# A change to a kernel

A Trainium2 kernel in raw Bass. Each change is traced through the code before it is run; then its result is given, and at the end why.

## The inputs

From the reference program:

~~~python
kernel_name = 'mk_flamingo_gated_d1_seqx_r8_158b79'
~~~

The reference program's inputs, by name, type and shape:

~~~text
x: float32 [4, 256, 256]
ctx_512: float32 [4, 256, 64]
g_xattn: float32 [1]
g_ffn: float32 [1]
L0_xattn_W_k: float32 [64, 64]
L0_xattn_b_k: float32 [64]
L0_xattn_ln_gamma: float32 [256]
L0_xattn_ln_beta: float32 [256]
L0_ffn_gate_weight: float32 [16, 256]
L0_ffn_e_score_correction_bias: float32 [16]
L0_ffn_gate_w: float32 [16, 128, 256]
L0_ffn_up_w: float32 [16, 128, 256]
L0_ffn_down_w: float32 [16, 256, 128]
L0_ffn_sh_gate_w: float32 [256, 256]
L0_ffn_sh_up_w: float32 [256, 256]
L0_ffn_sh_down_w: float32 [256, 256]
~~~

## The kernel

This version passes the check below. Parts that the changes do not touch are left out, as marked.

~~~python
from contextlib import ExitStack
import concourse.bass as bass
from concourse import mybir
F32 = mybir.dt.float32
F32R = mybir.dt.float32r
ALU = mybir.AluOpType
ACT = mybir.ActivationFunctionType
AX = mybir.AxisListType
P = 128
B, S, D = 4, 256, 256
CD = 64
E, FE = 16, 128
FS = 256
GROUPS, TOPK_GROUPS, TOPK = 4, 2, 4
ROUTED_SCALE = 2.5
NT = B * S // P
HALF = 4
HTOK = HALF * P
C = D // P
NSH = FS // P
NF = NSH + E
WCOL = 2 * C * P + D
GU = 2 * C * P
SIM_SCALE = float(D) ** -0.5
LN_EPS, SIM_EPS = 1e-5, 1e-6
PEN = float(2.0 ** 127)
OUT_OF_GROUP = -PEN / 2
WEIGHTED_LAST = (NSH, NSH + 1)
V_GAMMA, V_BETA, V_BIAS, V_GATES = 0, S, 2 * S, 2 * S + E
VROW = 2 * S + E + 2
def build(nc, x, ctxw, vecs, route_w, w_packed, out):
    x_v = x.rearrange("(t p) d -> p t d", p=P)
    out_v = out.rearrange("(t p) d -> p t d", p=P)
    w_v = w_packed.rearrange("n p c -> p n c")
    weight_rows = nc.dram_tensor("weight_rows", (2 * E, HTOK), F32, kind="Internal").ap()
    with ExitStack() as ctx:
        def sb(name, shape, dt=F32):
            return ctx.enter_context(nc.sbuf_tensor(name, shape, dt))
        def sem(name):
            return ctx.enter_context(nc.semaphore(name))
        bank = [ctx.enter_context(nc.psum_tensor(f"bank{i}", [P, 512], F32)) for i in range(8)]
        gate_ps, up_ps = bank[0:2], bank[2:4]
        acc_ps = [bank[4:6], bank[6:8]]
        kv_ps, kvT_ps = bank[4], [bank[5], bank[6], bank[5], bank[5]]
        lnT_ps = [bank[0], bank[1], bank[6], bank[7]]
        qT_ps = [bank[2], bank[3], bank[6], bank[7]]
        sim_ps = [bank[0], bank[1], bank[6], bank[7]]
        hT_ps = [bank[2], bank[3], bank[6], bank[7]]
        logitT_ps, logit_ps = [bank[4], bank[6]], [bank[5], bank[7]]
        first_row_ps = bank[6]
        fin_ps = [bank[4], bank[5], bank[0], bank[1]]
        ident = sb("ident", [P, P])
        before = sb("before", [P, GROUPS, GROUPS])
        zeros = sb("zeros", [P, HTOK], F32R)
        half_neg = sb("half_neg", [P, 2])
        vec = sb("vec", [P, VROW])
        gamma, beta = vec[:, V_GAMMA:V_GAMMA + S], vec[:, V_BETA:V_BETA + S]
        gamma_scaled = sb("gamma_scaled", [P, S])
        gates = sb("gates", [P, 2])
        cw = sb("cw", [CD + 1, B * S + CD])
        gw = sb("gw", [P, C, E])
        gw_parts = sb("gw_parts", [P, C, 2 * E], F32R)
        kv = sb("kv", [P, NT, CD])
        kvT = sb("kvT", [CD, B * S])
        xs = sb("xs", [P, NT, D])
        ln = sb("ln", [P, NT, D])
        lnT = sb("lnT", [P, B, C, S])
        qT = sb("qT", [CD, B, S])
        centred = sb("centred", [P, NT, S])
        logit = sb("logit", [P, NT, S])
        prob = sb("prob", [P, NT, S])
        x1 = sb("x1", [P, NT, D])
        hid = ln
        hT_hi = sb("hT_hi", [P, 2, C, HTOK], F32R)
        hT_lo = sb("hT_lo", [P, 2, C, HTOK], F32R)
        stats = sb("stats", [P, 3, NT, 6])
        meanvar = sb("meanvar", [P, 3, NT, 2])
        var_eps = sb("var_eps", [P, 3, NT])
        rstd = sb("rstd", [P, 3, NT])
        shift = sb("shift", [P, HALF])
        neg_max = sb("neg_max", [P, NT])
        exp_sum = sb("exp_sum", [P, NT])
        exp_rec = sb("exp_rec", [P, NT])
        attn_scale = sb("attn_scale", [P, NT])
# ... lines 85 to 109 left out
        act_hi, act_lo = sb("act_hi", [P, 2, HTOK], F32R), sb("act_lo", [P, 2, HTOK], F32R)
        ffnT = sb("ffnT", [P, 2, C, HTOK])
        x_in = [sem(f"x_in{b}") for b in range(B)]
        ctxw_in, vec_in, gw_in = sem("ctxw_in"), sem("vec_in"), sem("gw_in")
        w_in = [sem(f"w_in{i}") for i in range(2)]
        row_in = [sem(f"row_in{i}") for i in range(2)]
        rows_out = [sem(f"rows_out{c}") for c in range(2)]
        out_done = sem("out_done")
        ident_ready, consts_ready = sem("ident_ready"), sem("consts_ready")
        gates_ready, zeros_ready, warm_done = sem("gates_ready"), sem("zeros_ready"), sem("warm_done")
        kv_done, kvT_done = sem("kv_done"), sem("kvT_done")
        kv_ready, kvT_ready = sem("kv_ready"), sem("kvT_ready")
        dve_order = sem("dve_order")
        var_ready, rstd_ready = sem("var_ready"), sem("rstd_ready")
        def per_batch(name):
            return [sem(f"{name}{b}") for b in range(B)]
        ln_ready, lnT_done, lnT_ready = per_batch("ln_ready"), per_batch("lnT_done"), per_batch("lnT_ready")
        qT_done, qT_ready = per_batch("qT_done"), per_batch("qT_ready")
        sim_done, sim_read = per_batch("sim_done"), per_batch("sim_read")
        logits_ready, scale_ready, x1_ready = per_batch("logits_ready"), per_batch("scale_ready"), per_batch("x1_ready")
        max_ready, exp_ready = per_batch("max_ready"), per_batch("exp_ready")
        hid_ready, hT_done = per_batch("hid_ready"), per_batch("hT_done")
        hThi_ready, hTlo_ready = per_batch("hThi_ready"), per_batch("hTlo_ready")
        scaled_ready, gamma_ready, shift_ready = sem("scaled_ready"), sem("gamma_ready"), sem("shift_ready")
        gwhi_ready, gwlo_ready = sem("gwhi_ready"), sem("gwlo_ready")
        logitT_done, logitT_ready = sem("logitT_done"), sem("logitT_ready")
        logit_done, route_logit_ready, score_ready = sem("logit_done"), sem("route_logit_ready"), sem("score_ready")
# ... lines 137 to 145 left out
        def tiles(b):
            return (2 * b, 2 * b + 1)
        def batch_cols(b):
            return slice(b % 2 * S, (b % 2 + 1) * S)
# ... lines 150 to 153 left out
        def each_step(eng, step, between):
            def straight(first, last):
                for k in range(first, last):
                    step(k, k % 2, k)
                    for piece in between.get(k, ()):
                        piece()
            def loop(first, last):
                with eng.Fori(first // 2, last // 2) as j:
                    for s in range(2):
                        step(2 * j + s, s, first)
            straight(0, NF + 2)
            loop(NF + 2, 2 * NF - 2)
            straight(2 * NF - 2, 2 * NF)
        @block.sync
        def _(sp):
            def load_slice(n, par):
                sp.dma_start(w_raw[:, bass.ds(n, 1), :], w_v[:, bass.ds(n, 1), :]).then_inc(w_in[par], 16)
# ... lines 171 to 173 left out
            def write_rows(h):
                sp.wait_ge(blk_ready, h + 1)
                rows = weight_rows[h * E:(h + 1) * E, :].rearrange("(c n) (t q k) -> c q (n t) k", c=2, q=4, k=32)
                for c in range(2):
                    sp.dma_start(rows[c], w_blk[:, h, 32 * c:32 * c + 32]).then_inc(rows_out[c], 16)
            for b in range(B):
                sp.dma_start(xs[:, 2 * b:2 * b + 2, :], x_v[:, 2 * b:2 * b + 2, :]).then_inc(x_in[b], 16)
            ahead = 8
            for n in range(ahead):
                if n >= 2:
                    sp.wait_ge(w_in[n % 2], 16 * (n // 2))
                load_slice(n, n % 2)
            write_rows(0)
            sp.wait_ge(rows_out[0], 16)
# ... lines 188 to 211 left out
        def _(pool):
# ... lines 213 to 224 left out
            def root(layer, b):
                roots[0] += 1
                pool.wait_ge(var_ready, roots[0])
                t = slice(2 * b, 2 * b + 2)
                nc.gpsimd.tensor_tensor(rstd[:, layer, t], var_eps[:, layer, t], half_neg[:], ALU.pow)\
                  .then_inc(rstd_ready, 1)
# ... lines 231 to 234 left out
            def low_gu(k, n, par):
                low(k, n, par, slice(0, GU), hi_gu, lo_gu)
            def low_d(k, n, par):
                low(k, n, par, slice(GU, WCOL), hi_d, lo_d)
# ... lines 239 to 242 left out
                base = 0 if first + 1 < NF else NF
                if first + 1 < 2 * NF:
                    low_d(k + 1, k + (1 - base), 1 - par)
            for b in range(B):
                root(0, b)
            pool.wait_ge(gwhi_ready, 1)
            nc.gpsimd.tensor_tensor(gw_parts[:, :, E:2 * E], gw[:], gw_parts[:, :, 0:E].bitcast(F32), ALU.subtract)\
              .then_inc(gwlo_ready, 1)
            low_gu(0, 0, 0)
            root(1, 0)
            root(1, 1)
            pool.wait_ge(scaled_ready, 1)
            nc.gpsimd.tensor_tensor(x1[:, 3, :], prob[:, 3, :], xs[:, 3, :], ALU.add).then_inc(x1_ready[1], 1)
            root(2, 0)
            root(2, 1)
            pool.wait_ge(hid_ready[1], 2)
# ... lines 259 to 261 left out
            each_step(pool, step, {2: [lambda: root(1, 3)], 8: [lambda: root(2, 2)], 10: [lambda: root(2, 3)]})
        @block.scalar
        def _(act):
            act.dma_start(cw[:], ctxw).then_inc(ctxw_in, 16)
            act.dma_start(vec[:], vecs.partition_broadcast(P).rearrange("p o v -> p (o v)")).then_inc(vec_in, 16)
            act.dma_start(gw[:], route_w.rearrange("(c p) e -> p c e", p=P)).then_inc(gw_in, 16)
            def high(n, par, cols, done):
                nc.scalar.copy(w_hi[:, par, cols], w_raw[:, bass.ds(n, 1), cols].rearrange("p o c -> p (o c)"))\
                  .then_inc(done, 1)
            def high_gu(k, n, par, landed, free=True):
                if landed is not None:
                    act.wait_ge(w_in[par], landed)
                if free:
                    act.wait_ge(up_done, k - 1)
                high(n, par, slice(0, GU), hi_gu)
            def high_d(k, n, par, free=True):
                if free:
                    act.wait_ge(down_done, k - 1)
                high(n, par, slice(GU, WCOL), hi_d)
            def kvT_copy(b):
                act.wait_ge(kvT_done, b + 1)
                nc.scalar.copy(kvT[:, b * S:(b + 1) * S], kvT_ps[b][0:CD, batch_cols(b)]).then_inc(kvT_ready, 1)
            def kv_copy(h):
                act.wait_ge(kv_done, h + 1)
                nc.scalar.copy(kv[:, HALF * h:HALF * h + HALF, :].rearrange("p t d -> p (t d)"),
                               kv_ps[:, 0:HALF * CD]).then_inc(kv_ready, 1)
            def ln_copy(b):
                act.wait_ge(lnT_done[b], 1)
                nc.scalar.copy(lnT[:, b, :, :].rearrange("p c t -> p (c t)"), lnT_ps[b][:, :])\
                  .then_inc(lnT_ready[b], 1)
            def q_copy(b):
                act.wait_ge(qT_done[b], 1)
                nc.scalar.copy(qT[:, b, :], qT_ps[b][0:CD, 0:S]).then_inc(qT_ready[b], 1)
            def softmax_exp(b):
                act.wait_ge(max_ready[b], 1)
                for t in tiles(b):
                    nc.scalar.activation(prob[:, t, :], logit[:, t, :], ACT.Exp, bias=neg_max[:, t:t + 1],
                                         accum_out=exp_sum[:, t:t + 1]).then_inc(exp_ready[b], 1)
# ... lines 300 to 327 left out
            table_change = {6: lambda: (softmax_exp(2), softmax_exp(3)), 15: lambda: logit_exp(1)}
            kv_copy(0)
            kvT_copy(0)
            kvT_copy(1)
            act.wait_ge(vec_in, 16)
            nc.scalar.activation(gates[:], vec[:, V_GATES:V_GATES + 2], ACT.Tanh).then_inc(gates_ready, 1)
            nc.scalar.activation(gamma_scaled[:], gamma, ACT.Copy, scale=SIM_SCALE).then_inc(gamma_ready, 1)
            act.wait_ge(gw_in, 16)
            nc.scalar.copy(gw_parts[:, :, 0:E], gw[:]).then_inc(gwhi_ready, 1)
            ln_copy(0)
            ln_copy(1)
            q_copy(0)
            high_gu(0, 0, 0, 16, False)
            kv_copy(1)
            q_copy(1)
            kvT_copy(2)
            act.wait_ge(shift_ready, 1)
            for t in range(HALF, NT):
                nc.scalar.activation(ln[:, t, :], xs[:, t, :], ACT.Identity, scale=rstd[:, 0, t:t + 1],
                                     bias=shift[:, t - HALF:t - HALF + 1]).then_inc(ln_ready[t // 2], 1)
            softmax_exp(0)
            kvT_copy(3)
            ln_copy(2)
            ln_copy(3)
            softmax_exp(1)
            q_copy(2)
            q_copy(3)
            act.wait_ge(scale_ready[1], 1)
            nc.scalar.activation(prob[:, 3, :], prob[:, 3, :], ACT.Copy, scale=attn_scale[:, 3:4])\
              .then_inc(scaled_ready, 1)
            high_d(0, 0, 0, False)
            high_gu(1, 1, 1, 16, False)
            hidden_high(0)
# ... lines 361 to 371 left out
        def _(dve):
            order = [0]
            def mark(ins):
                order[0] += 1
                ins.then_inc(dve_order, 1)
                return order[0]
            def link(ins):
                dve.wait_ge(dve_order, mark(ins))
            def mean_var(layer, b, source, scale2, eps):
                marks = [mark(nc.vector.bn_stats(stats[:, layer, t, :], source(t))) for t in tiles(b)]
                for t, stats_done in zip(tiles(b), marks):
                    dve.wait_ge(dve_order, stats_done)
                    ins = nc.vector.bn_aggr(meanvar[:, layer, t, :], stats[:, layer, t, :])
                link(ins)
                ts = slice(2 * b, 2 * b + 2)
                nc.vector.tensor_scalar(var_eps[:, layer, ts], meanvar[:, layer, ts, 1], scale2, eps,
                                        ALU.mult, ALU.add).then_inc(var_ready, 1)
            def normalise(layer, b, n_root, source, dst, ready):
                dve.wait_ge(rstd_ready, n_root)
                for t in tiles(b):
                    nc.vector.tensor_scalar(dst[:, t, :], source[:, t, :], meanvar[:, layer, t, 0:1],
                                            rstd[:, layer, t:t + 1], ALU.subtract, ALU.mult).then_inc(ready[b], 1)
            def x_stats(b):
                dve.wait_ge(x_in[b], 16)
                mean_var(0, b, lambda t: xs[:, t, :], 1.0, LN_EPS)
            def sim_of(b, t):
                return sim_ps[b][:, (t % 2) * S:(t % 2 + 1) * S]
            def sim_stats(b):
                dve.wait_ge(sim_done[b], 1)
                mean_var(1, b, lambda t: sim_of(b, t), SIM_SCALE ** 2, SIM_EPS)
            def sim_centre(b):
                for t in tiles(b):
                    nc.vector.scalar_tensor_tensor(centred[:, t, :], sim_of(b, t), meanvar[:, 1, t, 0:1], gamma_scaled[:],
                                                   ALU.subtract, ALU.mult).then_inc(sim_read[b], 1)
            def sim_logits(b, n_root):
                dve.wait_ge(rstd_ready, n_root)
                dve.wait_ge(sim_read[b], 2)
                for t in tiles(b):
                    ins = nc.vector.scalar_tensor_tensor(logit[:, t, :], centred[:, t, :], rstd[:, 1, t:t + 1], beta,
                                                         ALU.mult, ALU.add)
                link(ins)
                ts = slice(2 * b, 2 * b + 2)
                nc.vector.tensor_reduce(neg_max[:, ts], logit[:, ts, :], AX.X, ALU.max, negate=True)\
                  .then_inc(max_ready[b], 1)
            def attention_scale(b):
                ts = slice(2 * b, 2 * b + 2)
                dve.wait_ge(exp_ready[b], 2)
                link(nc.vector.reciprocal(exp_rec[:, ts], exp_sum[:, ts]))
                nc.vector.tensor_scalar(attn_scale[:, ts], exp_rec[:, ts], gates[:, 0:1], None, ALU.mult)\
                  .then_inc(scale_ready[b], 1)
            def residual(b, ts=None):
                dve.wait_ge(scale_ready[b], 1)
                for t in ts or tiles(b):
                    nc.vector.scalar_tensor_tensor(x1[:, t, :], prob[:, t, :], attn_scale[:, t:t + 1], xs[:, t, :],
                                                   ALU.mult, ALU.add).then_inc(x1_ready[b], 1)
            def x1_stats(b):
                dve.wait_ge(x1_ready[b], 2)
                mean_var(2, b, lambda t: x1[:, t, :], 1.0, LN_EPS)
            def hidden_low(b):
                dve.wait_ge(hThi_ready[b], 1)
                cols = slice(b % 2 * S, (b % 2 + 1) * S)
                nc.vector.tensor_tensor(hT_lo[:, b // 2, :, cols], hT_ps[b][:, :].rearrange("p (c t) -> p c t", c=C),
                                        hT_hi[:, b // 2, :, cols].bitcast(F32), ALU.subtract)\
                  .then_inc(hTlo_ready[b], 1)
# ... lines 436 to 474 left out
            def add_logits(h):
                dve.wait_ge(logit_done, h + 1)
                both = logit_ps[h][:, 0:HALF * 2 * E].rearrange("p (t r e) -> p t e r", r=2, e=E)
                nc.vector.tensor_reduce(route_logit[:, h, :, :], both, AX.X, ALU.add).then_inc(route_logit_ready, 1)
            def score_groups(h):
                dve.wait_ge(score_ready, h + 1)
                bias = vec[:, V_BIAS:V_BIAS + E].unsqueeze(1).to_broadcast([P, HALF, E])
                link(nc.vector.tensor_scalar(inv_score[:, h], inv_score[:, h], 1.0, None, ALU.add))
                link(nc.vector.reciprocal(score[:, HALF * h:HALF * h + HALF, :], inv_score[:, h]))
                link(nc.vector.tensor_tensor(choice[:], score[:, HALF * h:HALF * h + HALF, :], bias, ALU.add))
                nc.vector.tensor_tensor(pairs[:, :, 0:3], member[:, :, 0:3], member[:, :, 1:4], ALU.add)
                nc.vector.tensor_tensor(pairs[:, :, 3:5], member[:, :, 0:2], member[:, :, 2:4], ALU.add)
                link(nc.vector.tensor_tensor(pairs[:, :, 5:6], member[:, :, 0:1], member[:, :, 3:4], ALU.add))
                link(nc.vector.tensor_reduce(gscore[:].rearrange("p t g -> p (t g)"), pairs[:], AX.X, ALU.max))
# ... lines 489 to 531 left out
                nc.vector.scalar_tensor_tensor(own, fin_ps[b][:, :], gates[:, 1:2], own, ALU.mult, ALU.add)\
                  .then_inc(res_ready, 1)
            nc.vector.memset(zeros[:].bitcast(F32), 0.0).then_inc(zeros_ready, 1)
            x_stats(0)
            x_stats(1)
            normalise(0, 0, 1, xs, ln, ln_ready)
            normalise(0, 1, 2, xs, ln, ln_ready)
            x_stats(2)
            x_stats(3)
            dve.wait_ge(gamma_ready, 1)
            sim_stats(0)
            dve.wait_ge(rstd_ready, 4)
            nc.vector.scalar_tensor_tensor(shift[:], meanvar[:, 0, HALF:NT, 0], -1.0, rstd[:, 0, HALF:NT],
                                           ALU.mult, ALU.mult).then_inc(shift_ready, 1)
            sim_centre(0)
            sim_logits(0, 5)
            sim_stats(1)
            sim_centre(1)
            sim_logits(1, 6)
            dve.wait_ge(gates_ready, 1)
            attention_scale(0)
            residual(0)
            attention_scale(1)
            x1_stats(0)
            residual(1, (2,))
            x1_stats(1)
            normalise(2, 0, 7, x1, hid, hid_ready)
            normalise(2, 1, 8, x1, hid, hid_ready)
            hidden_low(0)
            hidden_low(1)
            sim_stats(2)
            sim_centre(2)
            dve.wait_ge(consts_ready, 2 + 2 * GROUPS - 1)
            add_logits(0)
            score_groups(0)
            each_step(dve, step, {
                0: [rank_groups, mask_groups],
                1: [lambda: pick_experts(0)],
                2: [lambda: sim_stats(3), lambda: sim_centre(3)],
                4: [lambda: sim_logits(2, 9)],
                5: [lambda: sim_logits(3, 10)],
                7: [lambda: attention_scale(2), lambda: residual(2)],
                8: [lambda: x1_stats(2)],
                9: [lambda: attention_scale(3), lambda: residual(3)],
                10: [lambda: x1_stats(3)],
                11: [lambda: normalise(2, 2, 11, x1, hid, hid_ready), lambda: normalise(2, 3, 12, x1, hid, hid_ready)],
                12: [lambda: hidden_low(2), lambda: hidden_low(3)],
                14: [lambda: add_logits(1)],
                15: [lambda: score_groups(1), rank_groups],
# ... lines 581 to 588 left out
            result(3)
        @block.tensor
        def _(pe):
            wk = cw[:, B * S:B * S + CD]
            def project(h):
                for t in range(HALF):
                    positions = slice((HALF * h + t) * P, (HALF * h + t + 1) * P)
                    last = nc.tensor.matmul(kv_ps[:, t * CD:(t + 1) * CD], cw[:, positions], wk,
                                            start=True, stop=True)
                last.then_inc(kv_done, 1)
            def project_transposed(b):
                nc.tensor.matmul(kvT_ps[b][0:CD, batch_cols(b)], wk, cw[:, b * S:(b + 1) * S], start=True, stop=True)\
                  .then_inc(kvT_done, 1)
            def transposes(b, dst, source, ready, done):
                for i, t in enumerate(tiles(b)):
                    pe.wait_ge(ready[b], i + 1)
                    for c in range(C):
                        last = nc.tensor.transpose(dst[b][:, c * S + i * P:c * S + (i + 1) * P],
                                                   source[:, t, c * P:(c + 1) * P], ident[:])
                last.then_inc(done[b], 1)
            def query(b):
                pe.wait_ge(lnT_ready[b], 1)
                pe.wait_ge(kv_ready, b // 2 + 1)
                for c in range(C):
                    last = nc.tensor.matmul(qT_ps[b][0:CD, 0:S], kv[:, 2 * b + c, :], lnT[:, b, c, :],
                                            start=(c == 0), stop=(c == C - 1))
                last.then_inc(qT_done[b], 1)
            def similarity(b):
                pe.wait_ge(qT_ready[b], 1)
                pe.wait_ge(kvT_ready, b + 1)
                for i in range(2):
                    last = nc.tensor.matmul(sim_ps[b][:, i * S:(i + 1) * S], qT[:, b, i * P:(i + 1) * P],
                                            kvT[:, b * S:(b + 1) * S], start=True, stop=True)
                last.then_inc(sim_done[b], 1)
            def hidden(b):
                pe.wait_ge(sim_read[b], 2)
                transposes(b, hT_ps, hid, hid_ready, hT_done)
            def route(h):
                for b in (2 * h, 2 * h + 1):
                    pe.wait_ge(hThi_ready[b], 1)
                pe.wait_ge(gwlo_ready, 1)
                pe.wait_ge(kv_ready, 2)
                pe.wait_ge(kvT_ready, B)
                if h == 1:
                    pe.wait_ge(hTlo_ready[2], 1)
# ... lines 634 to 725 left out
            def keep_warm(n, spare):
                for i in range(n):
                    last = nc.tensor.matmul(spare[:, :], zeros[:, 0:P], zeros[:], start=True, stop=True)
                last.then_inc(warm_done, 1)
            pe.wait_ge(zeros_ready, 1)
            keep_warm(10, bank[7])
            pe.wait_ge(ctxw_in, 16)
            project(0)
            project_transposed(0)
            project_transposed(1)
            keep_warm(3, bank[7])
            pe.wait_ge(ident_ready, 2)
            transposes(0, lnT_ps, ln, ln_ready, lnT_done)
            transposes(1, lnT_ps, ln, ln_ready, lnT_done)
            keep_warm(2, bank[7])
            query(0)
            pe.wait_ge(kv_ready, 1)
            project(1)
            similarity(0)
            query(1)
            pe.wait_ge(kvT_ready, 2)
            project_transposed(2)
            similarity(1)
            keep_warm(4, bank[7])
            pe.wait_ge(kvT_ready, 3)
            project_transposed(3)
            for b in (2, 3):
                transposes(b, lnT_ps, ln, ln_ready, lnT_done)
            for b in (2, 3):
                query(b)
            for b in (2, 3):
                similarity(b)
            keep_warm(6, bank[5])
            hidden(0)
            hidden(1)
            first_gate(0)
# ... lines 762 to 771 left out
def kernel(x, ctx_512, g_xattn, g_ffn, L0_xattn_W_k, L0_xattn_b_k, L0_xattn_ln_gamma, L0_xattn_ln_beta,
# ... lines 773 to 777 left out
    def arr(a):
        return np.asarray(a)
# ... lines 780 to 783 left out
        return np.concatenate(parts + [down.transpose(0, 2, 1)], axis=2)
    tokens = B * S
    ctxT = arr(ctx_512).reshape(tokens, CD).T
    ones = np.ones((1, tokens), np.float32)
    wk = np.concatenate([arr(L0_xattn_W_k).T, arr(L0_xattn_b_k).reshape(1, CD)], axis=0)
    sh = slices(arr(L0_ffn_sh_gate_w).reshape(NSH, P, D), arr(L0_ffn_sh_up_w).reshape(NSH, P, D),
                arr(L0_ffn_sh_down_w).reshape(D, NSH, P).transpose(1, 0, 2))
    arrays = {
        "x_in": arr(x).reshape(tokens, D),
        "ctxw_in": np.concatenate([np.concatenate([ctxT, ones], axis=0), wk], axis=1),
        "vecs_in": np.concatenate([arr(a).reshape(-1) for a in (
            L0_xattn_ln_gamma, L0_xattn_ln_beta, L0_ffn_e_score_correction_bias, g_xattn, g_ffn)]).reshape(1, -1),
        "route_in": arr(L0_ffn_gate_weight).T,
# ... lines 797 to 800 left out
    args = [nc.dram_tensor(k, v.shape, F32, kind="ExternalInput").ap() for k, v in arrays.items()]
    out = nc.dram_tensor("out", (tokens, D), F32, kind="ExternalOutput").ap()
# ... lines 803 to 806 left out
~~~

## The check

Each version is built for the chip and then run in the instruction-level simulator with its race detector on. The run must end, and the outputs must be finite and agree with the reference within bounds. A version can fail by a data race, a semaphore race, a deadlock, NaN or inf, wrong values, a read of memory that it has not written, or a refusal by the build. The simulator fills memory that was never written with NaN and refuses most reads of bytes that still belong to an earlier tile.

## Change 1, to the kernel above

~~~diff
--- before.py
+++ after.py
@@ -23,12 +23,13 @@
 GU = 2 * C * P
 SIM_SCALE = float(D) ** -0.5
 LN_EPS, SIM_EPS = 1e-5, 1e-6
+ROW_EPS = SIM_EPS / SIM_SCALE ** 2
 PEN = float(2.0 ** 127)
 OUT_OF_GROUP = -PEN / 2
 WEIGHTED_LAST = (NSH, NSH + 1)
 V_GAMMA, V_BETA, V_BIAS, V_GATES = 0, S, 2 * S, 2 * S + E
 VROW = 2 * S + E + 2
-def build(nc, x, ctxw, vecs, route_w, w_packed, out):
+def build(nc, x, xt, ctxw, vecs, route_w, w_packed, out):
     x_v = x.rearrange("(t p) d -> p t d", p=P)
     out_v = out.rearrange("(t p) d -> p t d", p=P)
     w_v = w_packed.rearrange("n p c -> p n c")
@@ -41,10 +42,10 @@
         bank = [ctx.enter_context(nc.psum_tensor(f"bank{i}", [P, 512], F32)) for i in range(8)]
         gate_ps, up_ps = bank[0:2], bank[2:4]
         acc_ps = [bank[4:6], bank[6:8]]
-        kv_ps, kvT_ps = bank[4], [bank[5], bank[6], bank[5], bank[5]]
-        lnT_ps = [bank[0], bank[1], bank[6], bank[7]]
-        qT_ps = [bank[2], bank[3], bank[6], bank[7]]
-        sim_ps = [bank[0], bank[1], bank[6], bank[7]]
+        kv_ps = bank[4]
+        kvT_ps = [bank[5], bank[3], bank[5], bank[3]]
+        qT_ps = [bank[2], bank[2], bank[2], bank[5]]
+        sim_ps, scaled_ps = [bank[0], bank[1], bank[6], bank[7]], [bank[6], bank[7]]
         hT_ps = [bank[2], bank[3], bank[6], bank[7]]
         logitT_ps, logit_ps = [bank[4], bank[6]], [bank[5], bank[7]]
         first_row_ps = bank[6]
@@ -55,29 +56,30 @@
         half_neg = sb("half_neg", [P, 2])
         vec = sb("vec", [P, VROW])
         gamma, beta = vec[:, V_GAMMA:V_GAMMA + S], vec[:, V_BETA:V_BETA + S]
-        gamma_scaled = sb("gamma_scaled", [P, S])
         gates = sb("gates", [P, 2])
-        cw = sb("cw", [CD + 1, B * S + CD])
+        cw = sb("cw", [CD + 1, CD + B * S])
+        wk_mean = sb("wk_mean", [CD + 1, CD])
+        ctx_sum = sb("ctx_sum", [CD + 1, B])
         gw = sb("gw", [P, C, E])
         gw_parts = sb("gw_parts", [P, C, 2 * E], F32R)
         kv = sb("kv", [P, NT, CD])
         kvT = sb("kvT", [CD, B * S])
+        kvT_gamma = sb("kvT_gamma", [CD, 2 * S])
         xs = sb("xs", [P, NT, D])
-        ln = sb("ln", [P, NT, D])
-        lnT = sb("lnT", [P, B, C, S])
+        xT = sb("xT", [P, B, C, S])
         qT = sb("qT", [CD, B, S])
-        centred = sb("centred", [P, NT, S])
+        scaled = sb("scaled", [P, HALF, S])
         logit = sb("logit", [P, NT, S])
         prob = sb("prob", [P, NT, S])
         x1 = sb("x1", [P, NT, D])
-        hid = ln
+        hid = sb("hid", [P, NT, D])
         hT_hi = sb("hT_hi", [P, 2, C, HTOK], F32R)
         hT_lo = sb("hT_lo", [P, 2, C, HTOK], F32R)
         stats = sb("stats", [P, 3, NT, 6])
         meanvar = sb("meanvar", [P, 3, NT, 2])
         var_eps = sb("var_eps", [P, 3, NT])
         rstd = sb("rstd", [P, 3, NT])
-        shift = sb("shift", [P, HALF])
+        row_eps = sb("row_eps", [P, NT])
         neg_max = sb("neg_max", [P, NT])
         exp_sum = sb("exp_sum", [P, NT])
         exp_rec = sb("exp_rec", [P, NT])
@@ -110,27 +112,28 @@
         act_hi, act_lo = sb("act_hi", [P, 2, HTOK], F32R), sb("act_lo", [P, 2, HTOK], F32R)
         ffnT = sb("ffnT", [P, 2, C, HTOK])
         x_in = [sem(f"x_in{b}") for b in range(B)]
-        ctxw_in, vec_in, gw_in = sem("ctxw_in"), sem("vec_in"), sem("gw_in")
+        xT_in = [sem(f"xT_in{b}") for b in range(B)]
+        ctx0_in, ctx_in, vec_in, gw_in = sem("ctx0_in"), sem("ctx_in"), sem("vec_in"), sem("gw_in")
         w_in = [sem(f"w_in{i}") for i in range(2)]
         row_in = [sem(f"row_in{i}") for i in range(2)]
         rows_out = [sem(f"rows_out{c}") for c in range(2)]
         out_done = sem("out_done")
         ident_ready, consts_ready = sem("ident_ready"), sem("consts_ready")
         gates_ready, zeros_ready, warm_done = sem("gates_ready"), sem("zeros_ready"), sem("warm_done")
+        wk_mean_ready, ctx_sum_ready = sem("wk_mean_ready"), sem("ctx_sum_ready")
         kv_done, kvT_done = sem("kv_done"), sem("kvT_done")
-        kv_ready, kvT_ready = sem("kv_ready"), sem("kvT_ready")
+        kv_ready, kvT_ready, kvT_gamma_ready = sem("kv_ready"), sem("kvT_ready"), sem("kvT_gamma_ready")
         dve_order = sem("dve_order")
         var_ready, rstd_ready = sem("var_ready"), sem("rstd_ready")
         def per_batch(name):
             return [sem(f"{name}{b}") for b in range(B)]
-        ln_ready, lnT_done, lnT_ready = per_batch("ln_ready"), per_batch("lnT_done"), per_batch("lnT_ready")
         qT_done, qT_ready = per_batch("qT_done"), per_batch("qT_ready")
         sim_done, sim_read = per_batch("sim_done"), per_batch("sim_read")
-        logits_ready, scale_ready, x1_ready = per_batch("logits_ready"), per_batch("scale_ready"), per_batch("x1_ready")
+        scaled_done = sem("scaled_done")
+        scale_ready, x1_ready = per_batch("scale_ready"), per_batch("x1_ready")
         max_ready, exp_ready = per_batch("max_ready"), per_batch("exp_ready")
         hid_ready, hT_done = per_batch("hid_ready"), per_batch("hT_done")
         hThi_ready, hTlo_ready = per_batch("hThi_ready"), per_batch("hTlo_ready")
-        scaled_ready, gamma_ready, shift_ready = sem("scaled_ready"), sem("gamma_ready"), sem("shift_ready")
         gwhi_ready, gwlo_ready = sem("gwhi_ready"), sem("gwlo_ready")
         logitT_done, logitT_ready = sem("logitT_done"), sem("logitT_ready")
         logit_done, route_logit_ready, score_ready = sem("logit_done"), sem("route_logit_ready"), sem("score_ready")
@@ -176,12 +179,23 @@
                 rows = weight_rows[h * E:(h + 1) * E, :].rearrange("(c n) (t q k) -> c q (n t) k", c=2, q=4, k=32)
                 for c in range(2):
                     sp.dma_start(rows[c], w_blk[:, h, 32 * c:32 * c + 32]).then_inc(rows_out[c], 16)
-            for b in range(B):
+            def load_x(b):
                 sp.dma_start(xs[:, 2 * b:2 * b + 2, :], x_v[:, 2 * b:2 * b + 2, :]).then_inc(x_in[b], 16)
+            def load_xT(b):
+                sp.dma_start(xT[:, b, :, :].rearrange("p c t -> p (c t)"), xt[b]).then_inc(xT_in[b], 16)
+            load_xT(0)
+            load_x(0)
+            load_xT(1)
+            load_x(1)
+            load_slice(0, 0)
+            load_xT(2)
+            load_xT(3)
+            load_slice(1, 1)
+            load_x(2)
+            load_x(3)
             ahead = 8
-            for n in range(ahead):
-                if n >= 2:
-                    sp.wait_ge(w_in[n % 2], 16 * (n // 2))
+            for n in range(2, ahead):
+                sp.wait_ge(w_in[n % 2], 16 * (n // 2))
                 load_slice(n, n % 2)
             write_rows(0)
             sp.wait_ge(rows_out[0], 16)
@@ -243,16 +257,12 @@
                 base = 0 if first + 1 < NF else NF
                 if first + 1 < 2 * NF:
                     low_d(k + 1, k + (1 - base), 1 - par)
-            for b in range(B):
-                root(0, b)
             pool.wait_ge(gwhi_ready, 1)
             nc.gpsimd.tensor_tensor(gw_parts[:, :, E:2 * E], gw[:], gw_parts[:, :, 0:E].bitcast(F32), ALU.subtract)\
               .then_inc(gwlo_ready, 1)
             low_gu(0, 0, 0)
             root(1, 0)
             root(1, 1)
-            pool.wait_ge(scaled_ready, 1)
-            nc.gpsimd.tensor_tensor(x1[:, 3, :], prob[:, 3, :], xs[:, 3, :], ALU.add).then_inc(x1_ready[1], 1)
             root(2, 0)
             root(2, 1)
             pool.wait_ge(hid_ready[1], 2)
@@ -262,7 +272,9 @@
             each_step(pool, step, {2: [lambda: root(1, 3)], 8: [lambda: root(2, 2)], 10: [lambda: root(2, 3)]})
         @block.scalar
         def _(act):
-            act.dma_start(cw[:], ctxw).then_inc(ctxw_in, 16)
+            first = CD + S
+            act.dma_start(cw[:, 0:first], ctxw[:, 0:first]).then_inc(ctx0_in, 16)
+            act.dma_start(cw[:, first:CD + B * S], ctxw[:, first:CD + B * S]).then_inc(ctx_in, 16)
             act.dma_start(vec[:], vecs.partition_broadcast(P).rearrange("p o v -> p (o v)")).then_inc(vec_in, 16)
             act.dma_start(gw[:], route_w.rearrange("(c p) e -> p c e", p=P)).then_inc(gw_in, 16)
             def high(n, par, cols, done):
@@ -280,15 +292,11 @@
                 high(n, par, slice(GU, WCOL), hi_d)
             def kvT_copy(b):
                 act.wait_ge(kvT_done, b + 1)
-                nc.scalar.copy(kvT[:, b * S:(b + 1) * S], kvT_ps[b][0:CD, batch_cols(b)]).then_inc(kvT_ready, 1)
-            def kv_copy(h):
-                act.wait_ge(kv_done, h + 1)
-                nc.scalar.copy(kv[:, HALF * h:HALF * h + HALF, :].rearrange("p t d -> p (t d)"),
-                               kv_ps[:, 0:HALF * CD]).then_inc(kv_ready, 1)
-            def ln_copy(b):
-                act.wait_ge(lnT_done[b], 1)
-                nc.scalar.copy(lnT[:, b, :, :].rearrange("p c t -> p (c t)"), lnT_ps[b][:, :])\
-                  .then_inc(lnT_ready[b], 1)
+                nc.scalar.copy(kvT[:, b * S:(b + 1) * S], kvT_ps[b][0:CD, 0:S]).then_inc(kvT_ready, 1)
+            def kv_copy(b):
+                act.wait_ge(kv_done, b + 1)
+                nc.scalar.copy(kv[:, 2 * b:2 * b + 2, :].rearrange("p t d -> p (t d)"),
+                               kv_ps[:, 2 * b * CD:2 * (b + 1) * CD]).then_inc(kv_ready, 1)
             def q_copy(b):
                 act.wait_ge(qT_done[b], 1)
                 nc.scalar.copy(qT[:, b, :], qT_ps[b][0:CD, 0:S]).then_inc(qT_ready[b], 1)
@@ -328,33 +336,23 @@
             table_change = {6: lambda: (softmax_exp(2), softmax_exp(3)), 15: lambda: logit_exp(1)}
             kv_copy(0)
             kvT_copy(0)
+            q_copy(0)
+            kv_copy(1)
             kvT_copy(1)
             act.wait_ge(vec_in, 16)
             nc.scalar.activation(gates[:], vec[:, V_GATES:V_GATES + 2], ACT.Tanh).then_inc(gates_ready, 1)
-            nc.scalar.activation(gamma_scaled[:], gamma, ACT.Copy, scale=SIM_SCALE).then_inc(gamma_ready, 1)
+            q_copy(1)
             act.wait_ge(gw_in, 16)
             nc.scalar.copy(gw_parts[:, :, 0:E], gw[:]).then_inc(gwhi_ready, 1)
-            ln_copy(0)
-            ln_copy(1)
-            q_copy(0)
             high_gu(0, 0, 0, 16, False)
-            kv_copy(1)
-            q_copy(1)
+            kv_copy(2)
             kvT_copy(2)
-            act.wait_ge(shift_ready, 1)
-            for t in range(HALF, NT):
-                nc.scalar.activation(ln[:, t, :], xs[:, t, :], ACT.Identity, scale=rstd[:, 0, t:t + 1],
-                                     bias=shift[:, t - HALF:t - HALF + 1]).then_inc(ln_ready[t // 2], 1)
+            kv_copy(3)
+            kvT_copy(3)
             softmax_exp(0)
-            kvT_copy(3)
-            ln_copy(2)
-            ln_copy(3)
-            softmax_exp(1)
             q_copy(2)
             q_copy(3)
-            act.wait_ge(scale_ready[1], 1)
-            nc.scalar.activation(prob[:, 3, :], prob[:, 3, :], ACT.Copy, scale=attn_scale[:, 3:4])\
-              .then_inc(scaled_ready, 1)
+            softmax_exp(1)
             high_d(0, 0, 0, False)
             high_gu(1, 1, 1, 16, False)
             hidden_high(0)
@@ -377,15 +375,20 @@
                 return order[0]
             def link(ins):
                 dve.wait_ge(dve_order, mark(ins))
-            def mean_var(layer, b, source, scale2, eps):
+            def mean_var(layer, b, source):
                 marks = [mark(nc.vector.bn_stats(stats[:, layer, t, :], source(t))) for t in tiles(b)]
                 for t, stats_done in zip(tiles(b), marks):
                     dve.wait_ge(dve_order, stats_done)
                     ins = nc.vector.bn_aggr(meanvar[:, layer, t, :], stats[:, layer, t, :])
                 link(ins)
-                ts = slice(2 * b, 2 * b + 2)
-                nc.vector.tensor_scalar(var_eps[:, layer, ts], meanvar[:, layer, ts, 1], scale2, eps,
-                                        ALU.mult, ALU.add).then_inc(var_ready, 1)
+                return slice(2 * b, 2 * b + 2)
+            def context_sum(b):
+                nc.vector.tensor_reduce(ctx_sum[:, b:b + 1], cw[:, CD + b * S:CD + (b + 1) * S], AX.X, ALU.add)\
+                  .then_inc(ctx_sum_ready, 1)
+            def keys_gamma(b):
+                dve.wait_ge(kvT_ready, b + 1)
+                nc.vector.tensor_tensor(kvT_gamma[:, b * S:(b + 1) * S], kvT[:, b * S:(b + 1) * S],
+                                        gamma[0:CD, :], ALU.mult).then_inc(kvT_gamma_ready, 1)
             def normalise(layer, b, n_root, source, dst, ready):
                 dve.wait_ge(rstd_ready, n_root)
                 for t in tiles(b):
@@ -393,23 +396,36 @@
                                             rstd[:, layer, t:t + 1], ALU.subtract, ALU.mult).then_inc(ready[b], 1)
             def x_stats(b):
                 dve.wait_ge(x_in[b], 16)
-                mean_var(0, b, lambda t: xs[:, t, :], 1.0, LN_EPS)
-            def sim_of(b, t):
-                return sim_ps[b][:, (t % 2) * S:(t % 2 + 1) * S]
+                ts = mean_var(0, b, lambda t: xs[:, t, :])
+                link(nc.vector.tensor_scalar(row_eps[:, ts], meanvar[:, 0, ts, 1], ROW_EPS, ROW_EPS * LN_EPS,
+                                             ALU.mult, ALU.add))
+            def columns(ps, t):
+                return ps[:, (t % 2) * S:(t % 2 + 1) * S]
             def sim_stats(b):
                 dve.wait_ge(sim_done[b], 1)
-                mean_var(1, b, lambda t: sim_of(b, t), SIM_SCALE ** 2, SIM_EPS)
-            def sim_centre(b):
+                ts = mean_var(1, b, lambda t: columns(sim_ps[b], t))
+                nc.vector.tensor_tensor(var_eps[:, 1, ts], meanvar[:, 1, ts, 1], row_eps[:, ts], ALU.add)\
+                  .then_inc(var_ready, 1)
+            def sim_scale(b):
                 for t in tiles(b):
-                    nc.vector.scalar_tensor_tensor(centred[:, t, :], sim_of(b, t), meanvar[:, 1, t, 0:1], gamma_scaled[:],
-                                                   ALU.subtract, ALU.mult).then_inc(sim_read[b], 1)
+                    nc.vector.tensor_tensor(scaled[:, t - HALF, :], columns(sim_ps[b], t), gamma, ALU.mult)\
+                      .then_inc(sim_read[b], 1)
             def sim_logits(b, n_root):
+                if b < 2:
+                    dve.wait_ge(scaled_done, b + 1)
+                else:
+                    dve.wait_ge(sim_read[b], 2)
                 dve.wait_ge(rstd_ready, n_root)
-                dve.wait_ge(sim_read[b], 2)
                 for t in tiles(b):
-                    ins = nc.vector.scalar_tensor_tensor(logit[:, t, :], centred[:, t, :], rstd[:, 1, t:t + 1], beta,
+                    of = columns(scaled_ps[b], t) if b < 2 else scaled[:, t - HALF, :]
+                    ins = nc.vector.scalar_tensor_tensor(logit[:, t, :], of, rstd[:, 1, t:t + 1], beta,
                                                          ALU.mult, ALU.add)
-                link(ins)
+                    if b < 2:
+                        ins.then_inc(sim_read[b], 1)
+                if b < 2:
+                    dve.wait_ge(sim_read[b], 2)
+                else:
+                    link(ins)
                 ts = slice(2 * b, 2 * b + 2)
                 nc.vector.tensor_reduce(neg_max[:, ts], logit[:, ts, :], AX.X, ALU.max, negate=True)\
                   .then_inc(max_ready[b], 1)
@@ -419,14 +435,16 @@
                 link(nc.vector.reciprocal(exp_rec[:, ts], exp_sum[:, ts]))
                 nc.vector.tensor_scalar(attn_scale[:, ts], exp_rec[:, ts], gates[:, 0:1], None, ALU.mult)\
                   .then_inc(scale_ready[b], 1)
-            def residual(b, ts=None):
+            def residual(b):
                 dve.wait_ge(scale_ready[b], 1)
-                for t in ts or tiles(b):
+                for t in tiles(b):
                     nc.vector.scalar_tensor_tensor(x1[:, t, :], prob[:, t, :], attn_scale[:, t:t + 1], xs[:, t, :],
                                                    ALU.mult, ALU.add).then_inc(x1_ready[b], 1)
             def x1_stats(b):
                 dve.wait_ge(x1_ready[b], 2)
-                mean_var(2, b, lambda t: x1[:, t, :], 1.0, LN_EPS)
+                ts = mean_var(2, b, lambda t: x1[:, t, :])
+                nc.vector.tensor_scalar(var_eps[:, 2, ts], meanvar[:, 2, ts, 1], LN_EPS, None, ALU.add)\
+                  .then_inc(var_ready, 1)
             def hidden_low(b):
                 dve.wait_ge(hThi_ready[b], 1)
                 cols = slice(b % 2 * S, (b % 2 + 1) * S)
@@ -532,49 +550,51 @@
                 nc.vector.scalar_tensor_tensor(own, fin_ps[b][:, :], gates[:, 1:2], own, ALU.mult, ALU.add)\
                   .then_inc(res_ready, 1)
             nc.vector.memset(zeros[:].bitcast(F32), 0.0).then_inc(zeros_ready, 1)
+            dve.wait_ge(ctx0_in, 16)
+            nc.vector.tensor_scalar(wk_mean[:], cw[:, 0:CD], -1.0 / S, None, ALU.mult).then_inc(wk_mean_ready, 1)
+            context_sum(0)
+            dve.wait_ge(ctx_in, 16)
+            context_sum(1)
             x_stats(0)
+            dve.wait_ge(vec_in, 16)
+            keys_gamma(0)
+            sim_stats(0)
+            keys_gamma(1)
             x_stats(1)
-            normalise(0, 0, 1, xs, ln, ln_ready)
-            normalise(0, 1, 2, xs, ln, ln_ready)
-            x_stats(2)
-            x_stats(3)
-            dve.wait_ge(gamma_ready, 1)
-            sim_stats(0)
-            dve.wait_ge(rstd_ready, 4)
-            nc.vector.scalar_tensor_tensor(shift[:], meanvar[:, 0, HALF:NT, 0], -1.0, rstd[:, 0, HALF:NT],
-                                           ALU.mult, ALU.mult).then_inc(shift_ready, 1)
-            sim_centre(0)
-            sim_logits(0, 5)
+            context_sum(2)
+            context_sum(3)
+            sim_logits(0, 1)
             sim_stats(1)
-            sim_centre(1)
-            sim_logits(1, 6)
             dve.wait_ge(gates_ready, 1)
             attention_scale(0)
             residual(0)
+            x1_stats(0)
+            sim_logits(1, 2)
+            normalise(2, 0, 3, x1, hid, hid_ready)
             attention_scale(1)
-            x1_stats(0)
-            residual(1, (2,))
+            residual(1)
             x1_stats(1)
-            normalise(2, 0, 7, x1, hid, hid_ready)
-            normalise(2, 1, 8, x1, hid, hid_ready)
             hidden_low(0)
+            normalise(2, 1, 4, x1, hid, hid_ready)
+            x_stats(2)
             hidden_low(1)
             sim_stats(2)
-            sim_centre(2)
+            sim_scale(2)
+            x_stats(3)
             dve.wait_ge(consts_ready, 2 + 2 * GROUPS - 1)
             add_logits(0)
             score_groups(0)
             each_step(dve, step, {
                 0: [rank_groups, mask_groups],
                 1: [lambda: pick_experts(0)],
-                2: [lambda: sim_stats(3), lambda: sim_centre(3)],
-                4: [lambda: sim_logits(2, 9)],
-                5: [lambda: sim_logits(3, 10)],
+                2: [lambda: sim_stats(3), lambda: sim_scale(3)],
+                4: [lambda: sim_logits(2, 5)],
+                5: [lambda: sim_logits(3, 6)],
                 7: [lambda: attention_scale(2), lambda: residual(2)],
                 8: [lambda: x1_stats(2)],
                 9: [lambda: attention_scale(3), lambda: residual(3)],
                 10: [lambda: x1_stats(3)],
-                11: [lambda: normalise(2, 2, 11, x1, hid, hid_ready), lambda: normalise(2, 3, 12, x1, hid, hid_ready)],
+                11: [lambda: normalise(2, 2, 7, x1, hid, hid_ready), lambda: normalise(2, 3, 8, x1, hid, hid_ready)],
                 12: [lambda: hidden_low(2), lambda: hidden_low(3)],
                 14: [lambda: add_logits(1)],
                 15: [lambda: score_groups(1), rank_groups],
@@ -589,16 +609,27 @@
             result(3)
         @block.tensor
         def _(pe):
-            wk = cw[:, B * S:B * S + CD]
-            def project(h):
-                for t in range(HALF):
-                    positions = slice((HALF * h + t) * P, (HALF * h + t + 1) * P)
-                    last = nc.tensor.matmul(kv_ps[:, t * CD:(t + 1) * CD], cw[:, positions], wk,
-                                            start=True, stop=True)
+            wk = cw[:, 0:CD]
+            def context(b):
+                return cw[:, CD + b * S:CD + (b + 1) * S]
+            def project(b):
+                pe.wait_ge(ctx_sum_ready, b + 1)
+                if b >= 1:
+                    pe.wait_ge(kv_ready, b)
+                for t in tiles(b):
+                    own = kv_ps[:, t * CD:(t + 1) * CD]
+                    nc.tensor.matmul(own, context(b)[:, t % 2 * P:(t % 2 + 1) * P], wk, start=True, stop=False,
+                                     skip_group_check=True)
+                    last = nc.tensor.matmul(own, ctx_sum[:, b:b + 1].to_broadcast([CD + 1, P]), wk_mean[:],
+                                            start=False, stop=True, skip_group_check=True)
                 last.then_inc(kv_done, 1)
             def project_transposed(b):
-                nc.tensor.matmul(kvT_ps[b][0:CD, batch_cols(b)], wk, cw[:, b * S:(b + 1) * S], start=True, stop=True)\
-                  .then_inc(kvT_done, 1)
+                if b >= 2:
+                    pe.wait_ge(kvT_ready, b - 1)
+                own = kvT_ps[b][0:CD, 0:S]
+                nc.tensor.matmul(own, wk, context(b), start=True, stop=False, skip_group_check=True)
+                nc.tensor.matmul(own, wk_mean[:], ctx_sum[:, b:b + 1].to_broadcast([CD + 1, S]), start=False, stop=True,
+                                 skip_group_check=True).then_inc(kvT_done, 1)
             def transposes(b, dst, source, ready, done):
                 for i, t in enumerate(tiles(b)):
                     pe.wait_ge(ready[b], i + 1)
@@ -607,11 +638,15 @@
                                                    source[:, t, c * P:(c + 1) * P], ident[:])
                 last.then_inc(done[b], 1)
             def query(b):
-                pe.wait_ge(lnT_ready[b], 1)
-                pe.wait_ge(kv_ready, b // 2 + 1)
+                pe.wait_ge(xT_in[b], 16)
+                pe.wait_ge(kv_ready, b + 1)
+                if b in (1, 2):
+                    pe.wait_ge(qT_ready[b - 1], 1)
+                if b == 3:
+                    pe.wait_ge(kvT_ready, 3)
                 for c in range(C):
-                    last = nc.tensor.matmul(qT_ps[b][0:CD, 0:S], kv[:, 2 * b + c, :], lnT[:, b, c, :],
-                                            start=(c == 0), stop=(c == C - 1))
+                    last = nc.tensor.matmul(qT_ps[b][0:CD, 0:S], kv[:, 2 * b + c, :], xT[:, b, c, :],
+                                            start=(c == 0), stop=(c == C - 1), skip_group_check=True)
                 last.then_inc(qT_done[b], 1)
             def similarity(b):
                 pe.wait_ge(qT_ready[b], 1)
@@ -620,6 +655,12 @@
                     last = nc.tensor.matmul(sim_ps[b][:, i * S:(i + 1) * S], qT[:, b, i * P:(i + 1) * P],
                                             kvT[:, b * S:(b + 1) * S], start=True, stop=True)
                 last.then_inc(sim_done[b], 1)
+            def similarity_gamma(b):
+                pe.wait_ge(kvT_gamma_ready, b + 1)
+                for i in range(2):
+                    last = nc.tensor.matmul(scaled_ps[b][:, i * S:(i + 1) * S], qT[:, b, i * P:(i + 1) * P],
+                                            kvT_gamma[:, b * S:(b + 1) * S], start=True, stop=True)
+                last.then_inc(scaled_done, 1)
             def hidden(b):
                 pe.wait_ge(sim_read[b], 2)
                 transposes(b, hT_ps, hid, hid_ready, hT_done)
@@ -627,7 +668,7 @@
                 for b in (2 * h, 2 * h + 1):
                     pe.wait_ge(hThi_ready[b], 1)
                 pe.wait_ge(gwlo_ready, 1)
-                pe.wait_ge(kv_ready, 2)
+                pe.wait_ge(kv_ready, B)
                 pe.wait_ge(kvT_ready, B)
                 if h == 1:
                     pe.wait_ge(hTlo_ready[2], 1)
@@ -728,34 +769,31 @@
                     last = nc.tensor.matmul(spare[:, :], zeros[:, 0:P], zeros[:], start=True, stop=True)
                 last.then_inc(warm_done, 1)
             pe.wait_ge(zeros_ready, 1)
-            keep_warm(10, bank[7])
-            pe.wait_ge(ctxw_in, 16)
+            keep_warm(8, bank[7])
+            pe.wait_ge(ctx0_in, 16)
+            pe.wait_ge(wk_mean_ready, 1)
             project(0)
             project_transposed(0)
-            project_transposed(1)
-            keep_warm(3, bank[7])
-            pe.wait_ge(ident_ready, 2)
-            transposes(0, lnT_ps, ln, ln_ready, lnT_done)
-            transposes(1, lnT_ps, ln, ln_ready, lnT_done)
-            keep_warm(2, bank[7])
+            keep_warm(1, bank[7])
             query(0)
-            pe.wait_ge(kv_ready, 1)
+            pe.wait_ge(ctx_in, 16)
             project(1)
             similarity(0)
+            project_transposed(1)
             query(1)
-            pe.wait_ge(kvT_ready, 2)
-            project_transposed(2)
+            similarity_gamma(0)
             similarity(1)
-            keep_warm(4, bank[7])
-            pe.wait_ge(kvT_ready, 3)
-            project_transposed(3)
+            similarity_gamma(1)
             for b in (2, 3):
-                transposes(b, lnT_ps, ln, ln_ready, lnT_done)
+                project(b)
+                project_transposed(b)
             for b in (2, 3):
                 query(b)
             for b in (2, 3):
+                pe.wait_ge(sim_read[b - 2], 2)
                 similarity(b)
-            keep_warm(6, bank[5])
+                keep_warm(2, bank[b - 2])
+            pe.wait_ge(ident_ready, 2)
             hidden(0)
             hidden(1)
             first_gate(0)
@@ -784,13 +822,15 @@
         return np.concatenate(parts + [down.transpose(0, 2, 1)], axis=2)
     tokens = B * S
     ctxT = arr(ctx_512).reshape(tokens, CD).T
+    xT = arr(x).transpose(0, 2, 1).reshape(B, C, P, S).transpose(0, 2, 1, 3).reshape(B, P, C * S)
     ones = np.ones((1, tokens), np.float32)
     wk = np.concatenate([arr(L0_xattn_W_k).T, arr(L0_xattn_b_k).reshape(1, CD)], axis=0)
     sh = slices(arr(L0_ffn_sh_gate_w).reshape(NSH, P, D), arr(L0_ffn_sh_up_w).reshape(NSH, P, D),
                 arr(L0_ffn_sh_down_w).reshape(D, NSH, P).transpose(1, 0, 2))
     arrays = {
         "x_in": arr(x).reshape(tokens, D),
-        "ctxw_in": np.concatenate([np.concatenate([ctxT, ones], axis=0), wk], axis=1),
+        "xt_in": xT,
+        "ctxw_in": np.concatenate([wk, np.concatenate([ctxT, ones], axis=0)], axis=1),
         "vecs_in": np.concatenate([arr(a).reshape(-1) for a in (
             L0_xattn_ln_gamma, L0_xattn_ln_beta, L0_ffn_e_score_correction_bias, g_xattn, g_ffn)]).reshape(1, -1),
         "route_in": arr(L0_ffn_gate_weight).T,
~~~

### Trace

1. Hunks in order.
 - Constants and signature: `ROW_EPS` added, `xt` argument added.
 - Banks: `kv_ps` is bank 4, `kvT_ps` banks 5/3/5/3, `qT_ps` banks 2/2/2/5, `scaled_ps` banks 6/7; `lnT_ps` gone.
 - SBUF: `wk_mean`, `ctx_sum`, `kvT_gamma`, `xT`, `scaled`, `row_eps`, separate `hid`; `gamma_scaled`, `ln`, `lnT`, `centred`, `shift` gone.
 - Semaphores: `xT_in`, `ctx0_in`, `ctx_in`, `wk_mean_ready`, `ctx_sum_ready`, `kvT_gamma_ready`, `scaled_done` added; `ctxw_in` and the ln, logits, scaled, gamma and shift ones gone.
 - SP: new load order. Pool: layer-0 roots and the tile-3 add gone. ACT: split `cw` load, per-batch `kv_copy`, new order.
 - DVE: new sums, keys and statistics, new order and root numbers. PE: two-matmul projections, `similarity_gamma`, new waits and warm-up.
 - Host: `xt_in` added, `wk` moved first in `ctxw_in`.

2. Algebra. The old query was Σ_d r(x_d − m)·kv_d, with r the row's rstd. The new kv is kv − kv̄, from `wk_mean` = −wk/256 times the context sum. Because Σ(x_d − m)kv_d = Σ x_d(kv_d − kv̄), raw `xT` gives the query without r. The ones row sums to 256, so the bias cancels in the centred kv; it also cancels in the reference because Σ(x_d − m) = 0. The keys are centred as well, so each similarity row has zero mean over keys, which replaces `sim_centre`.

3. Is the epsilon right? The old result is r·c·s/sqrt(r²c²v + SIM_EPS), with c = `SIM_SCALE`. Dividing through gives s/sqrt(v + SIM_EPS/(c²r²)), and 1/r² is var + LN_EPS. `row_eps` is `ROW_EPS`·var + `ROW_EPS * LN_EPS`, exactly that. Gamma is applied to the keys or in `sim_scale`, and c has cancelled.

4. Layouts. `xT[b,p,c*S+t]` is x[b,t,c·128+p], which matches `kv[:, 2*b+c, :]` over positions c·128+p. Host `wk` sits in columns 0–63 and contexts start at 64, matching `context(b)`. The dictionary order x, xt, ctxw fits `build`; the call itself is left out.

5. First reads of new buffers.
 - `cw[:, 0:320]` lands on `ctx0_in`; DVE and PE both wait for it. Columns 320 on land on `ctx_in`; DVE waits before `context_sum(1)`, PE before `project(1)`.
 - `wk_mean` is awaited by `pe.wait_ge(wk_mean_ready, 1)`, `ctx_sum` by `pe.wait_ge(ctx_sum_ready, b + 1)`.
 - gamma and beta on DVE follow `dve.wait_ge(vec_in, 16)`, which replaces the dropped `gamma_ready`.
 - `row_eps` for b is linked in `x_stats(b)`, which precedes `sim_stats(b)` for 0, 1, 2, and 3 (the last in step 2).
 - `ident` is still awaited, before `hidden(0)`.

6. Accumulation in bank 4: `start=True` on 64 columns, then `start=False` on the same columns, tile after tile. The Trainium skill's PSUM page says `first_mm` clears bits for the whole bank while data stays. Tile 1's start therefore clears bits of tile 0's columns, but tile 0's pair is already issued and TensorE finishes in order; nothing adds there later. Bank 5, 3 and 2 pairs are likewise contiguous.

7. Bank 4 across engines: `project(1)` waits `kv_ready` ≥ 1, `project(3)` ≥ 3, so ACT's `kv_copy` of the previous batch has ended. `kvT_ps`: b=2 (bank 5) waits `kvT_ready` ≥ 1, b=3 (bank 3) ≥ 2. `query(3)` in bank 5 waits `kvT_ready` ≥ 3, which covers `kvT_copy(2)`. `query(1)` and `query(2)` wait for the previous q copy in bank 2. No gap there.

8. Do banks 6 and 7 clash? `similarity_gamma(0)` fills bank 6, DVE reads it in `sim_logits(0)` and increments `sim_read[0]` twice; `similarity(2)` follows `pe.wait_ge(sim_read[b - 2], 2)`. Bank 7 is the same with `sim_read[1]`. The next line, `keep_warm(2, bank[b - 2])`, overwrites banks 0 and 1. Their readers are `bn_stats` in `sim_stats(0)` and `sim_stats(1)`, whose marks DVE awaited on `dve_order` before issuing `sim_logits` of that batch; the same `sim_read` wait covers them.

9. Later users: `hidden(0)` writes bank 2, after `similarity(2)` waited `qT_ready[2]`. `hidden(1)` writes bank 3, after `similarity(3)` waited `kvT_ready` 4. Route's bank 4 has `kv_ready` ≥ B; bank 5 has `kvT_ready` ≥ B and `q_copy(3)` behind `qT_ready[3]`. These hold.

10. Root numbers. DVE `var_ready` order is sim 0, sim 1, x1 0, x1 1, sim 2, sim 3, x1 2, x1 3. Pool's printed roots are (1,0), (1,1), (2,0), (2,1), then (1,3), (2,2), (2,3); the (1,2) root falls in left-out lines 259–261. Consumers use 1, 2, 3, 4, 5, 6, 7, 8, consistent with four layer-0 roots removed. Pool counts with `roots[0]`, so no constant goes stale.

11. Deadlock walk, start. DVE sums contexts 0 and 1, then `keys_gamma(0)` waits `kvT_ready` 1; PE has issued both projections of batch 0, and ACT copies them. PE `query(0)`, ACT `q_copy(0)`, PE `project(1)` (sum 2 already done), `similarity(0)`. DVE proceeds to `keys_gamma(1)`, fed by `project_transposed(1)` and `kvT_copy(1)`. `context_sum(2)` and `(3)` come before `sim_logits(0)`, so `project(2)` needs nothing later. ACT needs `q_copy(1)` from `query(1)`, then `high_gu(0)`, which lets Pool's `low_gu` and `root(1,0)` run.

12. Middle. ACT `softmax_exp(0)` waits on `sim_logits(0, 1)`, which needs `scaled_done` 1 and `rstd_ready` 1. ACT then copies q 2 and 3; PE's queries 2 and 3 precede its `sim_read[0]` wait, and `query(3)` needs `kv_copy(3)` and `kvT_copy(2)`, both before the softmax. `attention_scale(1)` needs `softmax_exp(1)`, whose `sim_logits(1, 2)` is earlier on DVE. `hidden_low(0)` now precedes `normalise(2, 1, 4)`; it needs `hidden_high(0)` on ACT and `hidden(0)` on PE, which need only `hid_ready[0]`, already 2. `hidden_high` is partly left out. No cycle appears in printed lines.

13. `warm_done` now receives four increments (8, 1, 2, 2 matmuls) where there were five. No printed line waits on it; an unseen wait cannot be judged.

14. SP: slices 0 and 1 use separate semaphores, and n = 2 still waits `w_in[0]` ≥ 16, so two loads never share a count in flight. `residual(1)` now writes both `x1` tiles on DVE, giving `x1_ready[1]` 2, as `x1_stats(1)` awaits; the Pool wait on `scaled_ready` went with its producer.

15. Operand legality. The projections' stationary and moving broadcasts have step 0 on the free axis, with dim 0 still stepping a partition row, as the skill's SBUF page requires. All SBUF pairs on DVE start at partition 0. `sim_scale` and `sim_logits` each take one PSUM tensor input, which meets the PSUM page's limit of one. SBUF shrinks: −8 KiB −1 KiB against +4 +2 +0.25 KiB.

16. Weighing. No printed fault. Residual risks are the left-out readers of removed names, `warm_done`, and rounding near a routing tie. The riskiest new access is `similarity(2)` with `keep_warm` overwriting banks 6 and 0, closed by `pe.wait_ge(sim_read[b - 2], 2)`. The forecast is a pass.

Verdict before the run: it passes the check (chance of passing: 83 in 100).

### Result

The version passed the check.

## Why change 1 passed

A near version failed with a data race:

~~~text
PsumBankConflict: PSUM bank conflict (core 0): Activation READ(bank5) and the earlier DVE READ(bank5) both use PSUM bank 5, partitions 0-31, and nothing orders them: the earlier instruction is DVE instruction #10 and engine Activation is only synchronized with DVE instructions through #3.
Prior Instruction I-699 : DVE TensorTensor wait:S[kvT_done]>=1 out=[dt.float32@kvT_gamma_set:[[512, 64], [1, 256]]] in=[dt.float32@bank5_set:[[512, 64], [1, 256]], dt.float32@vec_set:[[530, 64], [1, 256]]] op=AluOpType.mult  update:S[kvT_gamma_ready]++1
[cut]
~~~

From that version to this one (the hunks that bear on the fault; 5 others are left out):

~~~diff
--- before.py
+++ after.py
@@ -43,5 +43,7 @@
         gate_ps, up_ps = bank[0:2], bank[2:4]
         acc_ps = [bank[4:6], bank[6:8]]
-        kv_ps, kvT_ps, qT_ps = bank[4], [bank[5], bank[5], bank[3], bank[3]], bank[2]
+        kv_ps = bank[4]
+        kvT_ps = [bank[5], bank[3], bank[5], bank[3]]
+        qT_ps = [bank[2], bank[2], bank[2], bank[5]]
         sim_ps, scaled_ps = [bank[0], bank[1], bank[6], bank[7]], [bank[6], bank[7]]
         hT_ps = [bank[2], bank[3], bank[6], bank[7]]
@@ -291,5 +293,5 @@
             def kvT_copy(b):
                 act.wait_ge(kvT_done, b + 1)
-                nc.scalar.copy(kvT[:, b * S:(b + 1) * S], kvT_ps[b][0:CD, batch_cols(b)]).then_inc(kvT_ready, 1)
+                nc.scalar.copy(kvT[:, b * S:(b + 1) * S], kvT_ps[b][0:CD, 0:S]).then_inc(kvT_ready, 1)
             def kv_copy(b):
                 act.wait_ge(kv_done, b + 1)
@@ -385,6 +387,6 @@
                   .then_inc(ctx_sum_ready, 1)
             def keys_gamma(b):
-                dve.wait_ge(kvT_done, b + 1)
-                nc.vector.tensor_tensor(kvT_gamma[:, b * S:(b + 1) * S], kvT_ps[b][0:CD, batch_cols(b)],
+                dve.wait_ge(kvT_ready, b + 1)
+                nc.vector.tensor_tensor(kvT_gamma[:, b * S:(b + 1) * S], kvT[:, b * S:(b + 1) * S],
                                         gamma[0:CD, :], ALU.mult).then_inc(kvT_gamma_ready, 1)
             def normalise(layer, b, n_root, source, dst, ready):
~~~

The easiest place to break was the gamma-scaled keys. ACT's `kvT_copy(b)` and DVE's `keys_gamma(b)` both need the same projection, which lands in a PSUM bank. In this version DVE waits `dve.wait_ge(kvT_ready, b + 1)` and reads `kvT[:, b * S:(b + 1) * S]` from SBUF, so ACT is the only engine that reads the projected keys from PSUM, and its copy is finished before DVE starts.

The near version had `dve.wait_ge(kvT_done, b + 1)` and read `kvT_ps[b]`. With `kvT_ps` at banks 5, 5, 3, 3, one increment of `kvT_done` released both DVE and ACT on bank 5. The message names the DVE TensorTensor with `wait:S[kvT_done]>=1`, which is `keys_gamma(0)`. The ACT side is cut: likely `kvT_copy(0)` or `kvT_copy(1)`, both in bank 5.

The deciding rule is in the message and agrees with the PSUM page: two engines on one bank and quadrant must be ordered, even when both only read.

Other new waits, such as `pe.wait_ge(kv_ready, b)`, also order bank reuse.

On a chip. No chip run of this version is shown, and a pass in the simulator leaves that open.

The trace in hindsight. The forecast was right. Steps 7 to 9 carried it, by tracing the reuse of the banks to waits.

One sentence of step 12 is too narrow. It says that `hidden_high(0)` and `hidden(0)` need only `hid_ready[0]`, but `hidden(b)` also has `pe.wait_ge(sim_read[b], 2)`, and on PE it comes after `similarity(3)` with its wait on `sim_read[1]`. Both counts come from `sim_logits(0, 1)` and `sim_logits(1, 2)`, which DVE issues before `hidden_low(0)`, so the conclusion stands. Recounted: four `warm_done` increments against five, root numbers 1 to 8, and SBUF falling by about 2.7 KiB per partition.

The gap is in coverage. Step 7 closes the `kvT_ps` banks against PE writes and ACT copies, but no step asks whether DVE reads those banks in `keys_gamma`; step 11 notes only its `kvT_ready` wait, as a deadlock matter.

Steps 10, 12 and 13 leaned on left-out lines: the (1,2) root, `hidden_high`, and any reader of `warm_done`. The pass settles those doubts for the simulator, along with the routing-tie doubt in step 16.

To carry over. When a change gives a matmul result a second consumer on another engine, check whether both read the PSUM bank on the same done semaphore: two reads of one bank and quadrant still need an order, or one consumer must take the SBUF copy after its ready semaphore.
